# A change to a kernel

A Trainium2 kernel in raw Bass. Each change is traced through the code before it is run; then its result is given, and at the end why.

## The inputs

From the reference program:

~~~python
kernel_name = 'mk_adaln_ffn_d1_seqx_r2_a35757'
_drawn_inputs = setup_inputs
def setup_inputs(seed: int=0):
    np.random.seed(seed)
    _w = jnp.asarray
    def _rec_inputs():
        import jax
        import jax.numpy as jnp
        _rk = jax.random.key(seed)
        x = 0.5 + 0.2887 * jax.random.normal(jax.random.fold_in(_rk, 1), (8, 1024, 512), jnp.float32)
        _lenS = 1024 - jax.random.randint(jax.random.fold_in(_rk, 7), (8,), 0, max(1, 1024 // 4) + 1, jnp.int32)
        _lenS2 = 1024 - jax.random.randint(jax.random.fold_in(_rk, 8), (8,), 0, max(1, 1024 // 4) + 1, jnp.int32)
        condB_zX = jax.random.uniform(jax.random.fold_in(_rk, 11), (8,), jnp.float32, 0.0, 0.983423)
        condB_zY = jax.random.uniform(jax.random.fold_in(_rk, 12), (8,), jnp.float32, 0.0, 0.979075)
        condB_zR = jax.random.uniform(jax.random.fold_in(_rk, 13), (8,), jnp.float32, 0.0, 0.9968)
        return (x, condB_zX, condB_zY, condB_zR)
    x, condB_zX, condB_zY, condB_zR = _rec_inputs()
    def _L0_cond_setup():
        import jax, jax.numpy as jnp
        import numpy as np
        key = jax.random.key(seed)
        k1, k2, k3, k4 = jax.random.split(key, 4)
        B, H, W = (64, 512, 512)
        return {'y': jax.random.uniform(k1, (B, H, W), dtype=jnp.float32), 'zX': jax.random.uniform(k2, (B, 1), dtype=jnp.float32), 'zY': jax.random.uniform(k3, (B, 1), dtype=jnp.float32), 'zR': jax.random.uniform(k4, (B, 1), dtype=jnp.float32), 'dx': 1, 'dy': 1}
    _L0_cond_all = _L0_cond_setup()
    _L0_cond_in = {k: v for k, v in _L0_cond_all.items() if k in ()}
    del _L0_cond_all
    def _L0_ffn_setup():
        import jax, jax.numpy as jnp
        import numpy as np
        LORA_DIM = 16
        LORA_TOKEN_INDEX = 1
        B, S, D, H = (4, 1024, 512, 2048)
        key = jax.random.key(seed)
        ks = jax.random.split(key, 6)
        x = jax.random.normal(ks[0], (B, S, D), dtype=jnp.float32)
        W1 = jax.random.normal(ks[1], (H, D), dtype=jnp.float32) * 0.02
        b1 = jnp.zeros((H,), dtype=jnp.float32)
        W2 = jax.random.normal(ks[2], (D, H), dtype=jnp.float32) * 0.02
        b2 = jnp.zeros((D,), dtype=jnp.float32)
        scale = jnp.asarray(0.001, dtype=jnp.float32)
        return {'x': x, 'W1': W1, 'b1': b1, 'W2': W2, 'b2': b2, 'scale': scale}
    _L0_ffn_all = _L0_ffn_setup()
    _L0_ffn_in = {k: v for k, v in _L0_ffn_all.items() if k in ('W1', 'b1', 'W2', 'b2', 'scale')}
    del _L0_ffn_all
    return {'x': x, 'condB_zX': condB_zX, 'condB_zY': condB_zY, 'condB_zR': condB_zR, 'L0_ffn_W1': _L0_ffn_in['W1'], 'L0_ffn_b1': _L0_ffn_in['b1'], 'L0_ffn_W2': _L0_ffn_in['W2'], 'L0_ffn_b2': _L0_ffn_in['b2'], 'L0_ffn_scale': _L0_ffn_in['scale']}
def setup_inputs(seed=0):
    import zlib
    import numpy as np
    out = dict(_drawn_inputs(seed))
    spreads = {'L0_ffn_b1': (0.0, 0.1), 'L0_ffn_b2': (0.0, 0.1)}
    factors = {'condB_zR': 3.461}
    for name, (base, spread) in spreads.items():
        noise = np.random.default_rng([zlib.crc32(name.encode()), seed]).standard_normal(out[name].shape)
        drawn = base * np.exp(spread * noise) if base else spread * noise
        out[name] = jnp.asarray(drawn.astype(out[name].dtype))
    for name, factor in factors.items():
        out[name] = (out[name] * factor).astype(out[name].dtype)
    return out
~~~

## The kernel

This version passes the check below.

~~~python
import concourse.bass as bass
from concourse import mybir
from contextlib import ExitStack
def adaln_ffn_kernel(nc: bass.Bass, xT, xs, x, z, w1, b1, w2, b2, out):
    f32 = mybir.dt.float32
    f32r = mybir.dt.float32r
    ALU = mybir.AluOpType
    ACT = mybir.ActivationFunctionType
    B, S, D = 8, 1024, 512
    NK, NI = 16, 8
    EP = nc.dram_tensor("ep_scratch", (B * 8, D), f32, kind="Internal").ap()
    EQ = nc.dram_tensor("eq_scratch", (4, B * 2, 4 * 128), f32, kind="Internal").ap()
    UV = nc.dram_tensor("uv_scratch", (NI, 2, 128, 512), f32, kind="Internal").ap()
    TD = nc.dram_tensor("td_scratch", (NI, 128, 512), f32, kind="Internal").ap()
    ctx = ExitStack()
    with ctx:
        def sb(name, shape, dt=f32):
            return ctx.enter_context(nc.sbuf_tensor(name, shape, dt))
        def sem(name):
            return ctx.enter_context(nc.semaphore(name))
        with ExitStack() as early:
            x0 = early.enter_context(nc.sbuf_tensor("x0", [128, 8, 1024], f32))
            s0 = early.enter_context(nc.sbuf_tensor("s0", [128, 4, 2, 512], f32))
            DG = early.enter_context(nc.sbuf_tensor("DG", [128, 4, 128], f32))
        W2l = sb("W2l", [128, NK, 512], f32r)
        W2h = sb("W2h", [128, NK, 512], f32r)
        yh0 = sb("yh0", [128, 5, 2, 512], f32r)
        yl0 = sb("yl0", [128, 5, 2, 512], f32r)
        yh1 = sb("yh1", [128, 2, 2, 512], f32r)
        yl1 = sb("yl1", [128, 2, 2, 512], f32r)
        gh = sb("gh", [128, 2, 512], f32r)
        gl = sb("gl", [128, 2, 512], f32r)
        W1h = sb("W1h", [128, 2, 5, 256], f32r)
        W1l = sb("W1l", [128, 2, 5, 256], f32r)
        y12 = [sb("y1", [128, 4, 512]), sb("y2", [128, 4, 512])]
        SS = sb("SS", [128, 2, 512])
        X = sb("X", [128, 6, 130])
        R1 = sb("R1", [128, 2, 4, 256])
        Ts = sb("Ts", [128, 4, 256])
        UVs = sb("UVs", [128, 4, 512])
        W2s = sb("W2s", [128, 2, 512])
        xr = sb("xr", [128, 4, 512])
        EB1 = sb("EB1", [128, 256])
        EB2 = sb("EB2", [128, 4, 128])
        XS = sb("XS", [128, 6, 18])
        SC = sb("SC", [128, 2, 4, 8])
        b1t = sb("b1t", [128, NK])
        scr = sb("scr", [128, 4, 8])
        wz = sb("wz", [128, 256], mybir.dt.bfloat16)
        junk = sb("junk", [128, 1])
        zt = sb("zt", [128, B, 4])
        zc = sb("zc", [128, 2, B])
        zn = sb("zn", [64, 6])
        po = [ctx.enter_context(nc.psum_tensor(f"po{t}", [128, 512], f32)) for t in range(4)]
        ph = [ctx.enter_context(nc.psum_tensor(f"ph{t}", [128, 512], f32)) for t in range(4)]
        y1, y2 = y12
        N = xr[0:64, 0:3, :]
        nW = xr[0:64, 3, :]
        nA = Ts[0:64, 0:2, :].rearrange("p a q -> p (a q)")
        nB = Ts[0:64, 2:4, :].rearrange("p a q -> p (a q)")
        class Mark:
            def __init__(self, sem_, value=None):
                self.sem, self.value = sem_, value
        class Engine:
            def __init__(self, name):
                self.sem, self.plan = sem(name), []
            def put(self, when, emit, *after):
                mark = Mark(self.sem)
                self.plan.append((when, len(self.plan), emit, after, mark))
                return mark
            def settle(self):
                self.plan.sort(key=lambda q: (round(q[0], 3), q[1]))
                n = 0
                for _, _, emit, _, mark in self.plan:
                    if mark.value is None:
                        n += 1
                        mark.value = n
            def run(self, e):
                seen = {}
                for _, _, emit, after, mark in self.plan:
                    for m in after:
                        if isinstance(m, tuple):
                            m = m[0][m[1]]
                        if m is not None and seen.get(m.sem.name, 0) < m.value:
                            e.wait_ge(m.sem, m.value)
                            seen[m.sem.name] = m.value
                    ins = emit(e)
                    if mark.sem is self.sem:
                        ins.then_inc(self.sem, 1)
        class Slot:
            def __init__(self, name):
                self.sem, self.count = sem(name), 0
            def dma(self, eng, when, pairs, *after, **kw):
                self.count += 16 * len(pairs)
                mark = Mark(self.sem, self.count)
                def emit(e):
                    for dst, src in pairs:
                        e.dma_start(dst, src, **kw).then_inc(self.sem, 16)
                eng.plan.append((when, len(eng.plan), emit, after, mark))
                return mark
        pe, act, dve, pool, sp = [Engine(n) for n in ("s_pe", "s_act", "s_dve", "s_pool", "s_sp")]
        d_z, d_zn, d_N, d_b1, d_ep = [Slot(n) for n in ("d_z", "d_zn", "d_N", "d_b1", "d_ep")]
        d_xs, d_e1, d_e2 = Slot("d_xs"), Slot("d_e1"), Slot("d_e2")
        d_x = [Slot(f"d_x{i}") for i in range(9)]
        d_r = [Slot(f"d_r{i}") for i in range(2)]
        d_t = [Slot(f"d_t{i}") for i in range(2)]
        d_ts = Slot("d_ts")
        d_us = [Slot("d_us"), Slot("d_vs")]
        d_uv = [Slot(f"d_uv{i}") for i in range(4)]
        d_w = [Slot(f"d_w{i}") for i in range(2)]
        d_xr, d_xa = Slot("d_xr"), Slot("d_xa")
        d_o = [Slot(f"d_o{t}") for t in range(4)]
        U = 0.2267
        def us(a):
            return (a - 31.6) / U
        def t0(b, h, i):
            if b == 0 and i == 0:
                return 420 if h else -6
            return 720 * b + (432 + 36 * i if h else 54 * i - (0 if b else 12))
        def sub(d0, *dims):
            return lambda t: bass.AP(t.tensor, d0, list(dims))
        class Marks(dict):
            def at(self, b, *rest):
                return (self, (b, *rest)) if 0 <= b < B else None
        loE, loL, l2E, l2L = Marks(), Marks(), Marks(), Marks()
        hiE, hiL = Marks(), Marks()
        p1, p2, p6, p5, p3, p7, p4 = Marks(), Marks(), Marks(), Marks(), Marks(), Marks(), Marks()
        c11, c22, c21, cpP, cpU, cpV = Marks(), Marks(), Marks(), Marks(), Marks(), Marks()
        stU, stV, ldU, ldV = Marks(), Marks(), Marks(), Marks()
        loB, loT, loQ, tops, stT, ldQ, outer = Marks(), Marks(), Marks(), Marks(), Marks(), Marks(), Marks()
        w2lo, w2hi, w2fold = Marks(), Marks(), Marks()
        ev, stO, ldX = Marks(), Marks(), Marks()
        ytile = Marks()
        ymul, yadd, sten = Marks(), Marks(), Marks()
        opd = Marks()
        addS = Marks()
        scal = Marks()
        k_z = d_z.dma(sp, us(0.0), [(zt[:, :, :].rearrange("p b i -> p (b i)"),
                                     bass.AP(z.tensor, 0, [[0, 128], [1, 32]]))])
        k_N = d_N.dma(act, us(0.1), [(N, bass.AP(x.tensor, 0, [[S * D, 8], [2 * D, 8], [D, 3], [1, D]]))])
        k_zn = d_zn.dma(sp, us(0.3), [(zn[:, 0:4], bass.AP(z.tensor, 0, [[4, 8], [0, 8], [1, 4]]))])
        k_b1 = d_b1.dma(sp, us(9.0), [(b1t[:, :].rearrange("p (j c) -> p j c", j=4),
                                       b1.rearrange("(j p c) -> p j c", j=4, c=4))])
        m_wz = pool.put(us(0.0), lambda e: e.memset(wz[:, :], 0.0))
        m = pool.put(us(0.1), lambda e: e.memset(DG[0:64, 2, :], 0.0))
        m_sel = pool.put(us(0.2), lambda e: e.memset(DG[0:1, 2, :], 1.0), m)
        diagonal = lambda a, v: lambda e: e.affine_select(DG[:, a, :], v.broadcast_to([128, 128]), [[-1, 128]],
                                                          ALU.is_equal, 0.0, base=0, channel_multiplier=1)
        pool.put(us(2.6), diagonal(0, zt[:, 0, 0:1]), k_z)
        m_d1 = pool.put(us(2.7), diagonal(1, zt[:, 0, 1:2]))
        act.put(us(2.0), lambda e: e.activation(junk[:, :], zt[:, 0, 0:1], ACT.Gelu), k_z)
        def coefficients(when, zz, first):
            a = dve.put(when, lambda e: e.tensor_scalar(zz[3], zz[2], -1.0, None, ALU.mult), first)
            a = dve.put(when + 0.1, lambda e: e.tensor_tensor(zz[4], zz[0], zz[1], ALU.add))
            a = dve.put(when + 0.2, lambda e: e.tensor_scalar(zz[4], zz[4], -2.0, None, ALU.mult), a)
            return dve.put(when + 0.3, lambda e: e.tensor_tensor(zz[4], zz[4], zz[2], ALU.add), a)
        m_zn = coefficients(us(4.4), [zn[:, i:i + 1] for i in (0, 1, 2, 4, 5)], k_zn)
        m_zc = coefficients(us(3), [zt[:, :, 0], zt[:, :, 1], zt[:, :, 2], zc[:, 0, :], zc[:, 1, :]], k_z)
        m_dg = pool.put(us(4), diagonal(3, zc[:, 1, 0:1]), m_zc)
        m_nw = act.put(us(6.0), lambda e: e.activation(nW, N[:, 1, :], ACT.Identity, bias=zn[:, 5:6],
                                                       scale=zn[:, 4:5]), k_N, m_zn)
        m_na = pool.put(us(6.0), lambda e: e.tensor_tensor(nA, N[:, 0, :], N[:, 2, :], ALU.add), k_N)
        dve.put(us(6.0), lambda e: e.tensor_tensor(nB[:, 1:511], N[:, 1, 0:510], N[:, 1, 2:512], ALU.add), k_N)
        dve.put(us(6.1), lambda e: e.tensor_scalar(nB[:, 0:1], N[:, 1, 1:2], 2.0, None, ALU.mult))
        m = dve.put(us(6.2), lambda e: e.tensor_scalar(nB[:, 511:512], N[:, 1, 510:511], 2.0, None, ALU.mult))
        m2 = dve.put(us(6.3), lambda e: e.tensor_tensor(nW, nW, N[:, 1, :], ALU.mult), m_nw)
        m = dve.put(us(6.4), lambda e: e.scalar_tensor_tensor(nW, nB, zn[:, 0:1], nW, ALU.mult, ALU.add), m2)
        m = dve.put(us(6.5), lambda e: e.scalar_tensor_tensor(nW, nA, zn[:, 1:2], nW, ALU.mult, ALU.add), m, m_na)
        m_ep = dve.put(us(6.6), lambda e: e.tensor_scalar(
            N[:, 0, :].rearrange("p (c q) -> p c q", c=4), nW.rearrange("p (q c) -> p c q", c=4),
            zn[:, 3:4], None, ALU.mult), m)
        k_ep = d_ep.dma(sp, us(11.0), [(EP[:, :], N[:, 0, :]), (bass.AP(
            EQ.tensor, 0, [[128, 64], [8192, 4], [1, 128]]), N[:, 0, :])], m_ep)
        def scalars(b, when):
            k = d_xs.dma(sp, when - 80 if b else us(0.4),
                         [(XS[:, :, :].rearrange("p r s -> p (r s)"), xs[b])],
                         scal.at(b - 1))
            cen = XS[:, 1:5, 2:17:2]
            o, tb = SC[:, b % 2, :, :], scr[:, :, :]
            a = dve.put(when, lambda e: e.tensor_scalar(o, cen, zc[:, 0, b:b + 1], zc[:, 1, b:b + 1],
                                                        ALU.mult, ALU.add), k, m_zc,
                        w2fold.at(b - 2, 15), outer.at(b - 2, 7))
            c = dve.put(when + .1, lambda e: e.tensor_tensor(tb, XS[:, 0:4, 2:17:2], XS[:, 2:6, 2:17:2], ALU.add))
            a = dve.put(when + .2, lambda e: e.tensor_tensor(o, o, cen, ALU.mult), a)
            a = dve.put(when + .3, lambda e: e.scalar_tensor_tensor(o, tb, zt[:, b, 0:1], o, ALU.mult, ALU.add), a)
            c = dve.put(when + .4, lambda e: e.tensor_tensor(tb, XS[:, 1:5, 1:16:2], XS[:, 1:5, 3:18:2], ALU.add), a)
            scal[b,] = dve.put(when + .5, lambda e: e.scalar_tensor_tensor(o, tb, zt[:, b, 1:2], o,
                                                                          ALU.mult, ALU.add), c)
        Xs = [x0[:, n, 0:780].rearrange("p (r s) -> p r s", r=6) for n in range(8)] + [X[:, :, :]]
        four = lambda a: a.rearrange("p (c s) -> p c s", c=4)
        def stencil(b, n):
            h, q = divmod(n, 4)
            y_ = y12[h][:, :, 128 * q:128 * q + 128]
            if b == 0:
                s, pair = n, s0[:, n // 4 * 2 + n % 2, :, :]
                load = us((0.05, 0.6, 0.2, 0.5, 1.7, 1.8, 1.6, 1.9)[n])
                adds = us((0, 0, 8.1, 9.5, 0, 0, 11, 12.5)[n])
                adds = (adds, adds + 6)
                mul, fin = us((5.7, 10, 12.2, 7.6, 17.2, 9.9, 10.9, 21.1)[n]), us((9.8, 15, 16.8, 14.7, 22.6, 28, 17.9, 28.1)[n])
                fin = (fin, fin + 8.6, fin + 11.9)
                free_x, free_y, prev = [], [], None
            else:
                s, pair = 8, SS
                if b > 1 and n < 2:
                    T = t0(b - 2, 1, 4 + 2 * n)
                    load, adds, mul, fin = T - 43, (T - 6, T + 15.6), T + 25.1, (T + 27.9, T + 51.1, T + 62.9)
                else:
                    T = t0(b - 1, 0, n - 2 if b > 1 else n + 1)
                    load, adds, mul, fin = T - 12.9, (T + 19.5, T + 29.3), T + 31.7, (T + 33, T + 49.9, T + 60.7)
                    if b == 1 and n == 7:
                        load, adds, mul, fin = T - 5.5, (T + 16, T + 32.4), T + 26.1, (T + 49.1, T + 49.1, T + 51)
                free_y = [addS.at(b - 1, "S3"), opd.at(b - 1, 1), opd.at(b - 1, 4)] if h == 0 \
                    else [opd.at(b - 1, 5), opd.at(b - 1, 6)]
                past = (b, n - 1) if n else (b - 1, 7)
                prev, free_x = (None, []) if past[0] == 0 else (ytile.at(*past), [ymul.at(*past), yadd.at(*past)])
            x_, st, sd = Xs[s], four(pair[:, 0, :]), four(pair[:, 1, :])
            mid, up, down, left, right = [x_[:, r:r + 4, c:c + 128] for r, c in ((1, 1), (0, 1), (2, 1), (1, 0), (1, 2))]
            kx = d_x[s].dma(act if b == 0 and n in (0, 2) else sp, load, [(x_.rearrange("p r s -> p (r s)"), xT[b, n])], *free_x)
            by_pool = b > 0 or n in (2, 3, 6, 7)
            if by_pool:
                md = pool.put(adds[0], lambda e: e.tensor_tensor(sd, up, down, ALU.add), kx, prev,
                              scal.at(0) if b == 0 else None)
                yadd[b, n] = mt = pool.put(adds[1], lambda e: e.tensor_tensor(st, left, right, ALU.add))
            if b == 0 and n not in (3, 6):
                bank = (po[0], po[1], po[2], None, po[3], ph[1], None, ph[3])[n]
                terms = [(3, mid), (0, sd), (1, st)] if by_pool else [(0, up), (0, down), (1, left), (1, right), (3, mid)]
                def products(first, last):
                    def emit(e):
                        for a in range(first, last):
                            d, src = terms[a]
                            mm = e.matmul(four(bank[:, :]), DG[:, d, :], src, start=a == 0, stop=a == len(terms) - 1)
                        return mm
                    return emit
                at = us((5, 9.6, 14.9, 0, 17.8, 22.3, 0, 26.8)[n])
                if n == 0:
                    pe.put(at, products(0, 4), kx, m_d1)
                sten[0, n] = pe.put(at + 0.1, products(0 if n else 4, len(terms)), kx, m_dg, mt if by_pool else None)
                ymul[0, n] = a = act.put(mul, lambda e: e.activation(y_, mid, ACT.Square), kx)
                ytile[0, n] = dve.put(fin[0], lambda e: e.scalar_tensor_tensor(
                    y_, y_, zc[:, 0, 0:1], four(bank[:, :]), ALU.mult, ALU.add), a, m_zc, sten.at(0, n))
                return
            a = act.put(mul, lambda e: e.activation(y_, mid, ACT.Identity, bias=zc[:, 1, b:b + 1],
                                                    scale=zc[:, 0, b:b + 1]), kx, m_zc, *free_y)
            ymul[b, n] = a = dve.put(fin[0], lambda e: e.tensor_tensor(y_, y_, mid, ALU.mult), a)
            a = dve.put(fin[1], lambda e: e.scalar_tensor_tensor(y_, sd, zt[:, b, 0:1], y_, ALU.mult, ALU.add), a, md)
            ytile[b, n] = dve.put(fin[2], lambda e: e.scalar_tensor_tensor(y_, st, zt[:, b, 1:2], y_,
                                                                           ALU.mult, ALU.add), a, mt)
        A11, A12, A21, A22 = y1[:, 0:2, :], y1[:, 2:4, :], y2[:, 0:2, :], y2[:, 2:4, :]
        S1 = xr[:, 0:2, :]
        def parts(b, when, slot, src, free, *after):
            yh, yl, s = (yh0, yl0, slot) if slot < 5 else (yh1, yl1, slot - 5)
            a = act.put(when[0], lambda e: e.activation(yh[:, s, :, :], src, ACT.Copy), free, *after)
            opd[b, slot] = dve.put(when[1], lambda e: e.tensor_tensor(
                yl[:, s, :, :], src, yh[:, s, :, :].bitcast(f32), ALU.subtract), a)
        def operands(b):
            T = t0(b, 0, 0) - (294.9 if b else 282)
            if b:
                w0, w1_, w2_, w3, w4 = (T - 29.8, T - 22.5), (T + 3.7, T + 3.8), (T + 84.7, T + 97), (T + 99.4, T + 143.4), (T + 135.1, T + 141.3)
                ws1, ws2, ws3, ws4 = T + 73.5, T + 93.2, T + 155.3, T + 129.1
            else:
                w0, w1_, w2_, w3, w4 = (us(21.1), us(21.6)), (us(20.8), us(24.4)), (us(37.5), us(43.7)), (us(34.8), us(39.2)), (us(38), us(45.2))
                ws1, ws2, ws3, ws4 = us(29.1), us(34.7), us(38.4), us(38.2)
            left, hi = [ytile.at(b, n) for n in range(4)], [ytile.at(b, n) for n in range(4, 8)]
            parts(b, w0, 0, A11, p1.at(b - 1, 7), *left)
            parts(b, w1_, 1, A12, p2.at(b - 1, 7), *left)
            m1 = dve.put(ws1, lambda e: e.tensor_tensor(S1, A21, A22, ALU.add),
                         *hi, *([m_ep, k_ep] if b == 0 else []), *[stO.at(b - 1, 0, t) for t in range(2)])
            parts(b, w2_, 2, S1, p5.at(b - 1, 7), m1)
            addS[b, "S2"] = m2 = dve.put(ws2, lambda e: e.tensor_tensor(A11, A11, S1, ALU.subtract), opd.at(b, 0), m1, *left)
            parts(b, w3, 3, A11, p6.at(b - 1, 7), m2)
            addS[b, "S3"] = dve.put(ws3, lambda e: e.scalar_tensor_tensor(A21, A11, -1.0, A22, ALU.mult, ALU.subtract), m2)
            addS[b, "S4"] = m4 = dve.put(ws4, lambda e: e.tensor_tensor(A12, A12, A11, ALU.add), opd.at(b, 1), m2)
            parts(b, w4, 4, A12, p3.at(b - 1, 7), m4)
        def operands2(b):
            T = t0(b, 0, 0)
            w5, w6 = ((T - 14.6, T + 10.7), (T + 67.8, T + 72.5)) if b else ((110.6, 166), (125.6, 136))
            parts(b, w5, 5, A21, p7.at(b - 1, 7), addS.at(b, "S3"))
            parts(b, w6, 6, A22, p4.at(b - 1, 7), *[ytile.at(b, n) for n in range(4, 8)])
        def w1_plain():
            raw = R1[:, 0, :, :]
            k = d_t[0].dma(sp, us(2.2), [(raw.rearrange("p a q -> p (a q)"), w1[0])])
            m = pe.put(us(14), lambda e: e.matmul(ph[2][:, 0:256], DG[0:64, 2, :], N[:, 0, 0:256],
                                                  start=True, stop=True), m_ep, m_sel)
            for cd in range(4):
                h, c = divmod(cd, 2)
                blk = R1[:, 0, 2 * h:2 * h + 2, 128 * c:128 * c + 128]
                o = dve.put(us(15.8 + 0.1 * cd), lambda e, cd=cd, blk=blk: e.scalar_tensor_tensor(
                    blk, ph[2][:, 0:256].rearrange("p (a q) -> p a q", a=2), SC[:, 0, cd, 0:1], blk, ALU.mult, ALU.add),
                    m, k, scal.at(0))
            outer[0, 0] = o
            stU[0, 0] = stV[0, 0] = d_us[0].dma(sp, us(21.4), [(UV[0, h], raw[:, 2 * h:2 * h + 2, :]) for h in range(2)], o)
            a = act.put(us(15.1), lambda e: e.activation(W1h[:, 0, 0:3, :], raw[:, 1:4, :], ACT.Copy), o)
            loB[0, 0] = dve.put(us(19.1), lambda e: e.tensor_tensor(
                W1l[:, 0, 0:3, :], raw[:, 1:4, :], W1h[:, 0, 0:3, :].bitcast(f32), ALU.subtract), a)
            a = act.put(us(16.2), lambda e: e.activation(W1h[:, 0, 3, :], raw[:, 0, :], ACT.Copy))
            loT[0, 0] = tops[0, 0] = dve.put(us(23.2), lambda e: e.tensor_tensor(
                W1l[:, 0, 3, :], raw[:, 0, :], W1h[:, 0, 3, :].bitcast(f32), ALU.subtract), a)
        def w1_pair(b, i):
            T, f, j = t0(b, 0, i), i % 2, i // 2
            ahead = (-138, -113.4, -95) if i == 1 else (-138.3, -117.3, -103.2) if i == 2 else (-157.5, -116.6, -99.2)
            w = [T + a for a in (*ahead, -50.4, -49.6, -41.8, -33.9, -44.5, -31.7, -30.6, -12.9)]
            if b == 0 and i in (1, 2, 3):
                w = ((-73.7, -56.5, -36.4, -17.9, -15.1, 1.1, 5.7, -5.9, 13.7, 12.5, 40.2), (-26.6, -27.9, -15.1, 48.6, 63.9, 76.7, 65.1, 51, 73, 67.6, 77.6),
                     (-11.5, 33.7, 51.1, 99.2, 103.3, 119.7, 113.7, 103.8, 103.3, 126.9, 139.1))[i - 1]
            back = outer.at(b, i - 1) if i else outer.at(b - 1, 7)
            k = d_e1.dma(sp, w[0], [(EB1[:, :], EP[8 * b + j:8 * b + j + 1,
                         256 * (i % 2):256 * (i % 2) + 256].broadcast_to([128, 256]))], k_ep,
                         None if (b, i) == (0, 1) else back)
            even = EB1[:, :]
            plain = [stU.at(0, 0)] if (b, i) == (0, 2) else []
            free = [loT.at(b, i - 2), tops.at(b, i - 2)] if i > 1 else \
                [tops.at(b - 1, 6), loT.at(b - 1, 6)] if i == 0 else [loQ.at(b - 1, 6), loQ.at(b - 1, 7)]
            free += [loB.at(b, i - 2), *plain] if i > 1 else [loB.at(b - 1, 6)] if i == 0 else []
            for cd in range(4):
                h, c = divmod(cd, 2)
                m = act.put(w[1] + 1.7 * cd, lambda e, h=h, c=c, cd=cd: e.activation(
                    R1[:, f, 2 * h:2 * h + 2, 128 * c:128 * c + 128], even.rearrange("p (a q) -> p a q", a=2),
                    ACT.Copy, scale=SC[:, b % 2, cd, j:j + 1]), k, scal.at(b), *free)
            outer[b, i] = m
            k = d_r[f].dma(pool, w[2], [(R1[:, f, :, :].rearrange("p a q -> p (a q)"), w1[i])], m, accum_op=ALU.add)
            past = (b, i - 1) if i else (b - 1, 7)
            m = pool.put(w[3], lambda e: e.tensor_tensor(
                Ts[:, 0:4:2, :], R1[:, f, 0:1, :].broadcast_to([128, 2, 256]), R1[:, f, 1:3, :], ALU.subtract),
                k, None if (b, i) == (0, 1) else stT.at(*past), loT.at(*past), m_ep)
            m = pool.put(w[4], lambda e: e.tensor_tensor(Ts[:, 1, :], Ts[:, 0, :], R1[:, f, 2, :], ALU.subtract), m)
            tops[b, i] = m = pool.put(w[5], lambda e: e.tensor_tensor(Ts[:, 3, :], Ts[:, 1, :], R1[:, f, 3, :],
                                                                        ALU.add), m)
            stT[b, i] = d_ts.dma(sp, w[6], [(TD[i].rearrange("p (a q) -> p a q", a=2), Ts[:, 2:4, :])], m,
                                 ldQ.at(b - 1, i))
            free = p3.at(b, i - 2) if i > 1 else p4.at(b - 1, 0 if i == 0 else 7)
            a = act.put(w[7], lambda e: e.activation(W1h[:, f, 0:3, :], R1[:, f, 1:4, :], ACT.Copy), k, free)
            loB[b, i] = dve.put(w[8], lambda e: e.tensor_tensor(
                W1l[:, f, 0:3, :], R1[:, f, 1:4, :], W1h[:, f, 0:3, :].bitcast(f32), ALU.subtract), a)
            a = act.put(w[9], lambda e: e.activation(W1h[:, f, 3:5, :], Ts[:, 0:2, :], ACT.Copy), m, free)
            loT[b, i] = dve.put(w[10], lambda e: e.tensor_tensor(
                W1l[:, f, 3:5, :], Ts[:, 0:2, :], W1h[:, f, 3:5, :].bitcast(f32), ALU.subtract), a)
        def blk1(i):
            return (0, 0) if i == 0 else (1, 0 if i % 2 else 2)
        def w1_second(b, i):
            T, s = t0(b, 1, i), i % 2
            f, o = blk1(i)
            stage = R1[:, 1, 2 * s:2 * s + 2, :]
            free = [loB.at(b, 7), loT.at(b, 7)] if i < 2 else [loQ.at(b, i - 2)]
            if b == 0 and i == 0:
                raw = R1[:, 1, :, :]
                k = ldQ[0, 0] = ldU[0, 0] = ldV[0, 0] = d_t[0].dma(
                    sp, T - 66.6, [(raw[:, 2 * h:2 * h + 2, :], UV[0, h]) for h in range(2)], stU.at(0, 0), *free)
                a = act.put(T - 34.7, lambda e: e.activation(W1h[:, 0, 0:4, :], raw, ACT.Copy), k, p3.at(0, 6))
                loQ[0, 0] = dve.put(T - 30.1, lambda e: e.tensor_tensor(
                    W1l[:, 0, 0:4, :], raw, W1h[:, 0, 0:4, :].bitcast(f32), ALU.subtract), a)
                return
            if b == 0 and i == 1:
                free = [loQ.at(0, 0)]
            k = ldQ[b, i] = d_t[s].dma(sp, T - 75.3, [(stage, TD[i].rearrange("p (a q) -> p a q", a=2))], stT.at(b, i), *free)
            a = act.put(T - 33.8, lambda e: e.activation(W1h[:, f, o:o + 2, :], stage, ACT.Copy), k,
                        p3.at(b, 6) if i == 0 else p3.at(b, 7) if i < 3 else p4.at(b, i - 2))
            loQ[b, i] = dve.put(T - 30.4, lambda e: e.tensor_tensor(
                W1l[:, f, o:o + 2, :], stage, W1h[:, f, o:o + 2, :].bitcast(f32), ALU.subtract), a)
        def w2_when(b, n):
            if b and n < 4:
                T = t0(b - 1, 1, 4 + n)
                return T - 12.8, T + 11.5, T + 18.9
            if b == 0 and n < 8:
                return ((-43.6, 3.2, 12.5), (-49.2, 17.5, 37.3), (45.7, 64.4, 58.8), (63.9, 81.5, 89.5), (95.8, 123.1, 122.2), (120.7, 136.9, 139),
                        (150.9, 176.2, 167.9), (173.3, 191.3, 184.4))[n]
            T = t0(b, 0, (n - 4 if b else n) // 2)
            return (T + 31.9, T + 42.7, T + 45.6) if n % 2 else (T + 12.9, T + 22.5, T + 28)
        k_e2 = {}
        def w2_tile(b, n):
            k, (when, w_hi, w_lo), s = n ^ 1, w2_when(b, n), n % 2
            jk, ck = divmod(k, 4)
            past = (b, n - 1) if n else (b - 1, 15)
            if n % 4 == 0:
                k_e2[b, jk] = d_e2.dma(sp, when - 27, [(
                    EB2[:, :, :].rearrange("p a q -> p (a q)"), EQ[jk, 2 * b + 1:2 * b + 2, :].broadcast_to([128, 512]))],
                    k_ep, w2fold.at(*past))
            past2 = (b, n - 2) if n > 1 else (b - 1, 14 + n)
            kd = d_w[s].dma(sp, when - (29.9 if n % 2 else 36.1), [(W2s[:, s, :], w2[k])], w2lo.at(*past2))
            for a in range(4):
                m = dve.put(when + 1.5 * a, lambda e, a=a: e.scalar_tensor_tensor(
                    W2s[:, s, 128 * a:128 * a + 128], EB2[:, a, :], SC[:, b % 2, ck, 4 + a:5 + a],
                    W2s[:, s, 128 * a:128 * a + 128], ALU.mult, ALU.add), kd, k_e2[b, jk], scal.at(b))
            w2fold[b, n] = m
            done = l2E if k % 2 == 0 else l2L
            m = act.put(w_hi, lambda e: e.activation(W2h[:, k, :], W2s[:, s, :], ACT.Copy), m,
                        done.at(b - 1, 1, k // 2))
            w2lo[b, n] = dve.put(w_lo, lambda e: e.tensor_tensor(
                W2l[:, k, :], W2s[:, s, :], W2h[:, k, :].bitcast(f32), ALU.subtract), m)
        def product(when, bank, f, blk, yh, yl, s, first, *after):
            def emit(e):
                for c in range(2):
                    wc = slice(128 * c, 128 * c + 128)
                    e.matmul(bank[:, :], W1h[:, f, blk, wc], yh[:, s, c, :], start=first and c == 0, stop=False,
                             skip_group_check=not first)
                    e.matmul(bank[:, :], W1h[:, f, blk, wc], yl[:, s, c, :], start=False, stop=False,
                             skip_group_check=not first)
                    mm = e.matmul(bank[:, :], W1l[:, f, blk, wc], yh[:, s, c, :], start=False, stop=c == 1,
                                  skip_group_check=not first)
                return mm
            return pe.put(when, emit, *after)
        def layer2(when, b, h, i, late, tt):
            k = 2 * i + (1 if late == h else 0)
            k = 2 * i + 1 if (late, h) in ((0, 0), (1, 1)) else 2 * i
            def emit(e):
                for t in tt:
                    st = slice(128 * t, 128 * t + 128)
                    first, last = i == 0 and late == 0, i == NI - 1 and late == 1
                    e.matmul(po[t][:, :], gh[:, late, st], W2h[:, k, :], start=first, stop=False)
                    e.matmul(po[t][:, :], gh[:, late, st], W2l[:, k, :], start=False, stop=False)
                    mm = e.matmul(po[t][:, :], gl[:, late, st], W2h[:, k, :], start=False, stop=last)
                return mm
            after = [(loL if late else loE).at(b, h, i), w2lo.at(b, k ^ 1)]
            if i == 0 and late == 0:
                bb, hh = (b, 0) if h else (b - 1, 1)
                after += [ev.at(bb, hh, t) for t in tt]
            return pe.put(when, emit, *after)
        def gelu(b, h, i, late, bank, when, *after):
            k = 2 * i + 1 if (late, h) in ((0, 0), (1, 1)) else 2 * i
            m = act.put(when[0], lambda e: e.activation(bank[:, :], bank[:, :], ACT.Gelu, bias=b1t[:, k:k + 1]),
                        k_b1, *after)
            past = (b, h, i - 1) if i else (b, 0, 7) if h else (b - 1, 1, 7)
            a = act.put(when[1], lambda e: e.activation(gh[:, late, :], bank[:, :], ACT.Copy), m,
                        (l2L if late else l2E).at(*past))
            (loL if late else loE)[b, h, i] = dve.put(when[2], lambda e: e.tensor_tensor(
                gl[:, late, :], bank[:, :], gh[:, late, :].bitcast(f32), ALU.subtract), a)
        def half0(b, i):
            T, f = t0(b, 0, i), i % 2
            X, Y = ph[f], ph[2 + f]
            g = (b - 1, 1, i + 4)
            fx = [loE.at(b, 0, i - 2), loL.at(b, 0, i - 2)] if i > 1 else \
                [loL.at(b - 1, 1, 4 + i), loE.at(b - 1, 1, 6 + i)]
            fy = [loE.at(b, 0, i - 2)] if i > 1 else [loL.at(b - 1, 1, 6 + i), loE.at(b - 1, 1, 4 + i)]
            m = p1[b, i] = product(T, X, f, 0, yh0, yl0, 0, True, loB.at(b, i), opd.at(b, 0), *fx)
            cpP[b, i] = act.put(T + 3.9, lambda e: e.activation(UVs[:, 0, :], X[:, :], ACT.Copy), m,
                                (c11.at(b, i - 1) if b or i > 1 else None) if i else c22.at(b - 1, 6))
            m = p2[b, i] = product(T + 6, Y, f, 2, yh0, yl0, 1, True, loB.at(b, i), opd.at(b, 1), *fy)
            c11[b, i] = dve.put(T + 12.4, lambda e: e.tensor_tensor(Y[:, :], Y[:, :], UVs[:, 0, :], ALU.add),
                                m, cpP.at(b, i))
            m = p6[b, i] = product(T + 15, X, f, 4, yh0, yl0, 3, False, loT.at(b, i), opd.at(b, 3), cpP.at(b, i))
            cpU[b, i] = act.put(T + 21.5, lambda e: e.activation(UVs[:, 1, :], X[:, :], ACT.Copy), m,
                                (stU.at(b, i - 1) if b or i > 1 else None) if i else c21.at(b - 1, 6))
            stU[b, i] = d_us[0].dma(sp, T + 24.1, [(UV[i, 0], UVs[:, 1, :])], cpU.at(b, i), ldU.at(b - 1, i))
            m = p5[b, i] = product(T + 30, X, f, 3, yh0, yl0, 2, False, loT.at(b, i), opd.at(b, 2), cpU.at(b, i))
            cpV[b, i] = act.put(T + 33.1, lambda e: e.activation(UVs[:, 2, :], X[:, :], ACT.Copy), m,
                                (stV.at(b, i - 1) if b or i > 1 else None) if i else c21.at(b - 1, 7))
            stV[b, i] = d_us[1].dma(sp, T + 42.6, [(UV[i, 1], UVs[:, 2, :])], cpV.at(b, i), ldV.at(b - 1, i))
            m = p3[b, i] = product(T + 48, X, f, 1, yh0, yl0, 4, False, loB.at(b, i), opd.at(b, 4), cpV.at(b, i))
            gelu(b, 0, i, 0, Y, (T + 33.3, T + 35.3, T + 43.1), c11.at(b, i))
            gelu(b, 0, i, 1, X, (T + 58.1, T + 59.9, T + 63.8), p3.at(b, i))
        def half0_plain():
            T, first, second = t0(0, 0, 0), ph[2], ph[0]
            product(T, first, 0, 0, yh0, yl0, 0, True, loB.at(0, 0), opd.at(0, 0))
            m = product(T + 6, first, 0, 2, yh0, yl0, 1, False, opd.at(0, 1))
            product(T + 12, second, 0, 3, yh0, yl0, 0, True, loT.at(0, 0))
            p3[0, 0] = product(T + 18, second, 0, 1, yh0, yl0, 1, False)
            gelu(0, 0, 0, 0, first, (T + 14.9, T + 18.8, T + 47.2), m)
            gelu(0, 0, 0, 1, second, (T + 26.4, T + 32.7, T + 46.5), p3.at(0, 0))
        def half1_plain():
            T, first, second = t0(0, 1, 0), ph[2], ph[0]
            product(T, first, 0, 0, yh1, yl1, 0, True, loQ.at(0, 0), opd.at(0, 5), loE.at(0, 0, 6))
            m = product(T + 6, first, 0, 2, yh1, yl1, 1, False, opd.at(0, 6))
            product(T + 24, second, 0, 1, yh1, yl1, 0, True, loE.at(0, 0, 4), loL.at(0, 0, 6))
            p4[0, 0] = product(T + 30, second, 0, 3, yh1, yl1, 1, False)
            gelu(0, 1, 0, 0, first, (T + 12.4, T + 20.6, T + 24.7), m)
            gelu(0, 1, 0, 1, second, (T + 37.4, T + 46.2, T + 62.2), p4.at(0, 0))
        def half1(b, i):
            T = t0(b, 1, i)
            su, sv = ((1, 0), (2, 3))[i % 2]
            Z, Q = ph[i % 4], ph[(i + 2) % 4]
            f, o = blk1(i)
            free = c21.at(b, i - 2) if i > 1 + (b == 0) else (stU.at(b, 7), stV.at(b, 7))[i % 2]
            ldU[b, i] = d_uv[su].dma(sp, T - (3.4 if i else -6.6), [(UVs[:, su, :], UV[i, 0])], stU.at(b, i), free)
            free = c22.at(b, i - 2) if i > 1 + (b == 0) else (c11.at(b, 7), c22.at(b - 1, 7))[i % 2]
            ldV[b, i] = d_uv[sv].dma(sp, T - 31.3, [(UVs[:, sv, :], UV[i, 1])], stV.at(b, i), free)
            fz = [loE.at(b, 0, i + 4), loL.at(b, 0, i + 6)] if i < 2 else [loE.at(b, 0, i + 4), loE.at(b, 1, i - 2)] if i < 4 \
                else [loL.at(b, 1, i - 4), loE.at(b, 1, i - 2)]
            m = p7[b, i] = product(T, Z, f, o, yh1, yl1, 0, True, loQ.at(b, i), opd.at(b, 5), *fz)
            c22[b, i] = dve.put(T + 7.5, lambda e: e.tensor_tensor(Q[:, :], Z[:, :], UVs[:, sv, :], ALU.add),
                                m, ldV.at(b, i), loE.at(b, 0, i + 6) if i < 2 else loL.at(b, 1, i - 2))
            m = p4[b, i] = product(T + 18, Z, f, o + 1, yh1, yl1, 1, False, loQ.at(b, i), opd.at(b, 6), c22.at(b, i))
            c21[b, i] = dve.put(T + 38.7, lambda e: e.tensor_tensor(Z[:, :], Z[:, :], UVs[:, su, :], ALU.add),
                                m, ldU.at(b, i))
            gelu(b, 1, i, 0, Q, (T + 22.3, T + 22.9, T + 27.5), c22.at(b, i))
            gelu(b, 1, i, 1, Z, (T + 38.2, T + 42.6, T + 46.8), c21.at(b, i))
        def l2_of(b, h, i, T, h_next):
            plain = (b, h, i) == (0, 0, 7)
            spots = (12, 21, 24, 27) if h_next == 0 else (12, 15, 18, 21) if plain else (6, 9, 12, 15)
            for t in range(4):
                l2E[b, h, i] = layer2(T + spots[t], b, h, i, 0, [t])
            w = T + (36 if h_next == 0 or plain else 24)
            if i < NI - 1:
                l2L[b, h, i] = layer2(w, b, h, i, 1, [0, 1, 2, 3])
            else:
                for t in range(4):
                    l2L[b, h, i] = m = layer2(w + 3 * t, b, h, i, 1, [t])
                    ev[b, h, t] = dve.put(w + 3 * t + 5.7, lambda e, t=t: e.tensor_tensor(
                        xr[:, t, :], po[t][:, :], xr[:, t, :], ALU.add), m, ldX.at(b, h))
                    stO[b, h, t] = d_o[t].dma(sp, w + t + (18.1 if h_next == 0 else 18.4), [(
                        out[b, 512 * h + 128 * t:512 * h + 128 * t + 128, :], xr[:, t, :])], ev.at(b, h, t))
        def load_x(b, h):
            when = t0(b, 1, 1) + 71 if h else t0(b, 0, 5) + 69.4
            bb, hh = (b, 0) if h else (b - 1, 1)
            k = d_xr.dma(sp, when, [(xr[:, :, :], bass.AP(x.tensor, (b * S + 512 * h) * D,
                                                         [[D, 128], [128 * D, 4], [1, D]]))],
                         k_ep, *[stO.at(bb, hh, t) for t in range(4)],
                         addS.at(b, "S2") if h == 0 else addS.at(b + 1, "S2"),
                         opd.at(b, 2) if h == 0 else opd.at(b + 1, 2))
            ldX[b, h] = d_xa.dma(pool, when + (50 if h else 63.2), [(xr[:, :, :], bass.AP(b2.tensor, 0, [[0, 128], [0, 4], [1, D]]))],
                                 k, accum_op=ALU.add)
        scalars(0, us(7.5))
        for n in range(8):
            stencil(0, n)
        pe.put(us(3), lambda e: [e.matmul(ph[0][:, 0:256], wz[:, 0:128], wz[:, :], start=True, stop=True)
                                 for _ in range(20)][-1], m_wz)
        operands(0)
        for b in range(B):
            operands2(b)
            past = (b - 1, 1, 7)
            load_x(b, 0)
            for i in range(NI):
                if b or i:
                    w1_pair(b, i)
                else:
                    w1_plain()
                for n in range(2 * i, 2 * i + 2):
                    w2_tile(b, n)
                if b or i:
                    half0(b, i)
                else:
                    half0_plain()
                if past[0] >= 0:
                    l2_of(*past, t0(b, 0, i), 0)
                past = (b, 0, i)
            if b + 1 < B:
                scalars(b + 1, t0(b, 1, 0) - 20)
                for n in range(8):
                    stencil(b + 1, n)
            for i in range(NI):
                w1_second(b, i)
            if b + 1 < B:
                operands(b + 1)
            load_x(b, 1)
            for i in range(NI):
                if b or i:
                    half1(b, i)
                else:
                    half1_plain()
                l2_of(*past, t0(b, 1, i), 1)
                past = (b, 1, i)
        l2_of(*past, t0(B, 0, 0), 1)
        for q in (pe, act, dve, pool, sp):
            q.settle()
        block = ctx.enter_context(nc.Block())
        @block.sync
        def _(e):
            sp.run(e)
            for t in range(4):
                e.wait_ge(d_o[t].sem, d_o[t].count)
        @block.gpsimd
        def _(e):
            pool.run(e)
        @block.tensor
        def _(e):
            pe.run(e)
        @block.scalar
        def _(e):
            act.run(e)
        @block.vector
        def _(e):
            dve.run(e)
_INS = ["xT", "xs", "x", "z", "w1", "b1", "w2", "b2"]
def kernel(x, condB_zX, condB_zY, condB_zR, L0_ffn_W1, L0_ffn_b1, L0_ffn_W2, L0_ffn_b2, L0_ffn_scale):
    import numpy as _np
    import concourse.bacc as _bacc
    from concourse import mybir as _mybir
    from concourse.bass_utils import run_bass_kernel_spmd as _run
    x = _np.asarray(x)
    w1 = _np.asarray(L0_ffn_W1).reshape(4, 128, 4, 128, 4).transpose(0, 2, 3, 4, 1).reshape(8, 2, 128, 2, 2, 128)
    w1 = w1.transpose(0, 2, 3, 1, 4, 5).reshape(8, 128, 1024)
    w2 = _np.asarray(L0_ffn_W2).reshape(512, 4, 128, 4).transpose(1, 3, 2, 0).reshape(16, 128, 512)
    xT = _np.pad(x.transpose(0, 2, 1), ((0, 0), (1, 1), (1, 1)), mode="reflect")
    xT = xT[:, 4 * _np.arange(128)[:, None] + _np.arange(6)]
    xs = xT[:, :, :, 1:19].reshape(8, 128, 108)
    xT = xT[:, :, :, 128 * _np.arange(8)[:, None] + _np.arange(130)].transpose(0, 3, 1, 2, 4).reshape(8, 8, 128, 780)
    z = _np.stack([condB_zX, condB_zY, condB_zR, _np.full_like(condB_zX, _np.asarray(L0_ffn_scale).reshape(()))], axis=1)
    data = {
        "xT": xT, "xs": xs, "x": x, "z": z,
        "w1": w1, "b1": L0_ffn_b1, "w2": w2, "b2": L0_ffn_b2,
    }
    nc = _bacc.Bacc("TRN2", target_bir_lowering=False, num_devices=1)
    arrays, args = {}, []
    for name in _INS:
        a = _np.ascontiguousarray(data[name])
        arrays[f"in_{name}_dram"] = a
        args.append(nc.dram_tensor(f"in_{name}_dram", a.shape, _mybir.dt.from_np(a.dtype), kind="ExternalInput").ap())
    args.append(nc.dram_tensor("out_0_dram", (8, 1024, 512), _mybir.dt.float32, kind="ExternalOutput").ap())
    adaln_ffn_kernel(nc, *args)
    r = _run(nc, [arrays], core_ids=[0])
    return r.results[0]["out_0_dram"]
~~~

## The check

Each version is built for the chip and then run in the instruction-level simulator with its race detector on. The run must end, and the outputs must be finite and agree with the reference within bounds. A version can fail by a data race, a semaphore race, a deadlock, NaN or inf, wrong values, a read of memory that it has not written, or a refusal by the build. The simulator fills memory that was never written with NaN and refuses most reads of bytes that still belong to an earlier tile.

## Change 1, to the kernel above

~~~diff
--- before.py
+++ after.py
@@ -491,12 +491,17 @@
             if i < NI - 1:
                 l2L[b, h, i] = layer2(w, b, h, i, 1, [0, 1, 2, 3])
             else:
+                end = (b, h) == (B - 1, 1)
                 for t in range(4):
                     l2L[b, h, i] = m = layer2(w + 3 * t, b, h, i, 1, [t])
-                    ev[b, h, t] = dve.put(w + 3 * t + 5.7, lambda e, t=t: e.tensor_tensor(
-                        xr[:, t, :], po[t][:, :], xr[:, t, :], ALU.add), m, ldX.at(b, h))
-                    stO[b, h, t] = d_o[t].dma(sp, w + t + (18.1 if h_next == 0 else 18.4), [(
-                        out[b, 512 * h + 128 * t:512 * h + 128 * t + 128, :], xr[:, t, :])], ev.at(b, h, t))
+                    split = 2 if end and t == 3 else 1
+                    for c in range(split):
+                        cols = slice(512 // split * c, 512 // split * (c + 1))
+                        ev[b, h, t] = dve.put(w + 3 * t + 5.7 + 0.3 * c, lambda e, t=t, cols=cols: e.tensor_tensor(
+                            xr[:, t, cols], po[t][:, cols], xr[:, t, cols], ALU.add), m, ldX.at(b, h))
+                        queue = act if end and t % 2 and c < 1 else sp
+                        stO[b, h, t] = d_o[t].dma(queue, w + t + (18.1 if h_next == 0 else 18.4) + 0.3 * c, [(
+                            out[b, 512 * h + 128 * t:512 * h + 128 * t + 128, cols], xr[:, t, cols])], ev.at(b, h, t))
         def load_x(b, h):
             when = t0(b, 1, 1) + 71 if h else t0(b, 0, 5) + 69.4
             bb, hh = (b, 0) if h else (b - 1, 1)
~~~

### Trace

1. The diff has one hunk, inside `l2_of`, in the branch `i == NI - 1`.
- `end = (b, h) == (B - 1, 1)` is a new flag.
- `split` and `cols` cut token tile t == 3 of the last half into two 256-column pieces. This touches `xr[:, 3, cols]`, `po[3][:, cols]` and `out[...]`.
- The `dve.put` for `ev` gains `cols` and a 0.3 offset in its sort key.
- `queue` sends the stores of t == 1, and of t == 3 with c == 0, to `act`. They use semaphores `d_o1` and `d_o3`, and `d_o3` gets one extra 16.

2. Slices. `512 // split * c` groups from the left. With split 1 it gives `slice(0, 512)`, the whole old range. With split 2 it gives 0:256 for c = 0 and 256:512 for c = 1. Their union is the 512 columns with no overlap. The output block for (7,1,3) is rows 512+384 = 896 to 1023, shape [128, 256] on both sides of each DMA. For (0,0), a middle half such as (3,1), and (7,0), `end` is false. There split is 1, the queue is `sp`, and the key offset is 0, so the result is the old code.

3. Does the late lambda pick up the wrong columns? `emit` runs after all planning. The lambda binds `t=t, cols=cols` as defaults, so each piece keeps its own slice. The DMA pair is a list of access patterns built at the call, so it is fixed as well. `b` and `h` are used only in eager expressions, not in the lambda. This closes.

4. Which mark does each store wait on? `ev.at(b, h, t)` returns the tuple `(self, (b, h, t))`, and `run` resolves it with `m = m[0][m[1]]` after planning. `ev[7,1,3]` is written twice, so both stores of t == 3 resolve to the c = 1 mark. The c = 0 store could be wrong only if the c = 1 add came earlier in DVE order. The keys are w+14.7 for c = 0 and w+15.0 for c = 1, so the c = 1 add has the larger count. The Trainium skill's PSUM page calls the VectorE queue strict FIFO, and an engine-attached increment fires on completion. The count for c = 1 therefore includes the c = 0 increment. The store of c = 0 waits longer than it needs to, and is safe.

5. DVE neighbours. The call is `l2_of(7, 1, 7, t0(8,0,0), 1)`, with T = 720·8 − 12 = 5748 and w = T + 24 = 5772. Adds sit at 5777.7, 5780.7, 5783.7, 5786.7 and 5787.0. The last two write disjoint columns of `xr[:, 3, :]` and read disjoint columns of `po[3]`, so neither needs the other's result. Both name `m`, the layer2 mark for t = 3, and `ldX.at(7, 1)`. `m` is assigned before the inner loop and not rebound. TensorE's only access to `po[3]` at that point is the final product, which `m` covers. An add reads one PSUM input and one SBUF input and writes SBUF fp32, which VectorE may do.

6. Does a DMA on the ACT queue block ACT work that DVE or PE needs? The last ACT entries come from `gelu(7,1,7)`: T = 5040 + 432 + 252 = 5724, with its last activation at T + 42.6 = 5766.6. The new entries have keys w + 1 + 18.4 = 5791.4 and w + 3 + 18.4 = 5793.4. They sort last on ACT, t = 1 before t = 3. Each waits on `s_dve`, and DVE's remaining adds wait only on `s_pe` and `d_xa`. No cycle exists.

7. ACT may issue a DMA: the DMA page says that DMAs from SP and ACT are HWDGE. These are plain fp32 copies with no cast and no accumulation. 128 partitions in the slowest dimension give k = 16. The descriptor count is far below 65,535 per engine. `act.run` emits the DMA, and because `mark.sem` is the slot's semaphore, no `s_act` increment is attached. `settle` numbers only marks with value None, so ACT's own counts are unchanged.

8. Semaphore values on `d_o1`. There are sixteen stores at 16 each. The fifteenth, (7,0,1), reaches 240 and the last, (7,1,1), reaches 256. The last is now issued from ACT. Could an earlier wait be met by its increments? The SP wait for 240 belongs to `load_x(7,1)`, which lists `stO.at(7, 0, t)` for all t. That DMA's completion `k` gates the accumulate on Pool, whose mark is `ldX[7,1]`. `ldX[7,1]` gates the add `ev[7,1,1]`, and that gates the ACT store. So the 240 wait has passed before the ACT store is issued. DVE's waits on `stO.at(b - 1, 0, t)` in `operands` for b up to 7 precede that add in DVE's own order. This closes.

9. Semaphore values on `d_o3`. After (7,0,3) it holds 240. The c = 0 store is marked 256 (ACT) and the c = 1 store 272 (SP). The two stores are not ordered with each other, so a wait for 256 could be met by a mixture of their increments. The DMA page warns of exactly that for two DMAs in flight on one semaphore. Does anything wait for 256? `stO[7,1,3]` is overwritten with the 272 mark. Its readers would be `load_x(8,0)` or a later half, and neither is planned. The only remaining wait is `e.wait_ge(d_o[t].sem, d_o[t].count)`, with count 272. Seventeen DMAs sum to 272, so that wait needs every increment from both queues. The wait for 240 is ordered before both stores by the chain in step 8. This closes by the full-count wait.

10. The page also says to dedicate one semaphore to DMA, zero at first use. `d_o1` and `d_o3` carry only DMA increments from zero. No statement forbids two HWDGE queues adding to one semaphore; the Trainium skill does not say. The arithmetic of step 9 carries correctness, while a stricter builder or detector rule remains a small residual risk.

11. Memory after the stores. Nothing writes `xr` after the last adds. The c = 0 DMA reads columns 0:256 of `xr[:, 3, :]`, and by step 4 both adds have finished by then. The two stores write disjoint bytes of `out`. SP does not leave its block until 256, 256, 256 and 272 are met, which covers the ACT-issued stores.

12. The riskiest new access is the pair of stores from ACT and SP sharing `d_o3`. It is closed by the final SP wait on `d_o[3].count` = 272, together with the `ldX` chain that puts the 240 wait ahead of both. No race, cycle, missing column or illegal operand follows from the steps. The forecast is that the version passes.

Verdict before the run: it passes the check (chance of passing: 92 in 100).

### Result

The version passed the check.

## Why change 1 passed

A near version failed with a data race:

~~~text
PsumBankConflict: PSUM bank conflict (core 0): DVE READ(po3) and the earlier PE WRITE(po3) both use PSUM bank 3, partitions 0-31, and nothing orders them: the earlier instruction is PE instruction #5816 and engine DVE is only synchronized with PE instructions through #5813.
Prior Instruction I-9165 :  PE Matmult out=[dt.float32@po3_set+256:[[512, 128], [1, 256]]] in=[dt.float32r@W2h_set+7936:[[8192, 128], [1, 256]], dt.float32r@gl_set+896:[[1024, 128], [1, 128]]] start_tensor_calc=False stop_tensor_calc=True tile_size=(128, 128) tile_position=(0, 0)  update:S[s_pe]++1
[cut]
~~~

From that version to this one:

~~~diff
--- before.py
+++ after.py
@@ -399,5 +399,5 @@
                 return mm
             return pe.put(when, emit, *after)
-        def layer2(when, b, h, i, late, tt, cols=slice(0, 512)):
+        def layer2(when, b, h, i, late, tt):
             k = 2 * i + (1 if late == h else 0)
             k = 2 * i + 1 if (late, h) in ((0, 0), (1, 1)) else 2 * i
@@ -405,9 +405,8 @@
                 for t in tt:
                     st = slice(128 * t, 128 * t + 128)
-                    again = cols.start > 0
                     first, last = i == 0 and late == 0, i == NI - 1 and late == 1
-                    e.matmul(po[t][:, cols], gh[:, late, st], W2h[:, k, cols], start=first, stop=False, skip_group_check=again)
-                    e.matmul(po[t][:, cols], gh[:, late, st], W2l[:, k, cols], start=False, stop=False, skip_group_check=again)
-                    mm = e.matmul(po[t][:, cols], gl[:, late, st], W2h[:, k, cols], start=False, stop=last, skip_group_check=again)
+                    e.matmul(po[t][:, :], gh[:, late, st], W2h[:, k, :], start=first, stop=False)
+                    e.matmul(po[t][:, :], gh[:, late, st], W2l[:, k, :], start=False, stop=False)
+                    mm = e.matmul(po[t][:, :], gl[:, late, st], W2h[:, k, :], start=False, stop=last)
                 return mm
             after = [(loL if late else loE).at(b, h, i), w2lo.at(b, k ^ 1)]
@@ -493,13 +492,14 @@
                 l2L[b, h, i] = layer2(w, b, h, i, 1, [0, 1, 2, 3])
             else:
+                end = (b, h) == (B - 1, 1)
                 for t in range(4):
-                    split = 2 if (b, h, t) == (B - 1, 1, 3) else 1
+                    l2L[b, h, i] = m = layer2(w + 3 * t, b, h, i, 1, [t])
+                    split = 2 if end and t == 3 else 1
                     for c in range(split):
                         cols = slice(512 // split * c, 512 // split * (c + 1))
-                        at = w + 3 * t + 1.5 * c
-                        l2L[b, h, i] = m = layer2(at, b, h, i, 1, [t], cols)
-                        ev[b, h, t] = dve.put(at + 5.7, lambda e, t=t, cols=cols: e.tensor_tensor(
+                        ev[b, h, t] = dve.put(w + 3 * t + 5.7 + 0.3 * c, lambda e, t=t, cols=cols: e.tensor_tensor(
                             xr[:, t, cols], po[t][:, cols], xr[:, t, cols], ALU.add), m, ldX.at(b, h))
-                        stO[b, h, t] = d_o[t].dma(act if c < split - 1 else sp, w + t + (18.1 if h_next == 0 else 18.4) + 0.3 * c, [(
+                        queue = act if end and t % 2 and c < 1 else sp
+                        stO[b, h, t] = d_o[t].dma(queue, w + t + (18.1 if h_next == 0 else 18.4) + 0.3 * c, [(
                             out[b, 512 * h + 128 * t:512 * h + 128 * t + 128, cols], xr[:, t, cols])], ev.at(b, h, t))
         def load_x(b, h):
~~~

The easiest place to break is `po[3]`, one PSUM bank that two column adds now read. In this version `m = layer2(w + 3 * t, b, h, i, 1, [t])` stands before `for c in range(split)`, and its matmuls write `po[t][:, :]`. Both adds wait on that one mark, and it comes after TensorE's last write to the bank. The halved stores wait on the later add, since both resolve `ev[7,1,3]` to its last mark.

The near version called `layer2(at, ..., [t], cols)` inside the `c` loop. The add of columns 0:256 waited only for the first piece, while TensorE could still write columns 256:512 of the same bank. The message shows this: the write is at `po3_set+256`, PE instruction #5816, and DVE is synchronized only through #5813, three matmuls earlier. The columns are disjoint; the bank is not.

The deciding rule is in the message and in the Trainium skill's PSUM page: accesses by two engines must be ordered per bank and quadrant, not per address. By that page the near version's overlap would risk `PSUM_COLLISION` on a chip; not run there.

The two stores sharing `d_o3` are closed by the final wait for 272.

The trace in hindsight. The forecast was right. Step 5 decided it: one mark `m`, not rebound in the inner loop, covers the last product into `po[3]`. The trace named the shared `d_o3` as riskiest instead of this bank, though it closed both. Step 5 is false in "T = 720·8 − 12 = 5748" and "w = T + 24 = 5772": `(0 if b else 12)` is 0 at b = 8, so T = 5760 and w = 5784, with adds at 5789.7, 5792.7, 5795.7, 5798.7 and 5799.0. Step 6 is false in "5791.4" and "5793.4": the keys are 5803.4 and 5805.4, still last on ACT. The pass settles step 10's doubt for this builder and detector only.

To carry over. When the evacuation of a PSUM bank is split by columns, check that every piece waits for the last matmul into its quadrants of the bank, or that any later matmul there waits for that piece's read. A split that also divides the matmul lets the first read overlap the second write where that read waits only for the first piece and nothing holds the second write behind the read.
